# A change to a kernel

A Trainium2 kernel in raw Bass. Each change is traced through the code before it is run; then its result is given, and at the end why.

## The inputs

From the reference program:

~~~python
kernel_name = 'mk_metaformer_d4_conv_nhwc128_r4_2532b5'
~~~

The reference program's inputs, by name, type and shape:

~~~text
x: float32 [1, 128, 128, 32]
L0_conv_ln_in_w: float32 [32]
L0_conv_ln_in_b: float32 [32]
L0_conv_Wga: float32 [32, 32]
L0_conv_bga: float32 [32]
L0_conv_Wla: float32 [32, 32]
L0_conv_bla: float32 [32]
L0_conv_Wgb: float32 [32, 32]
L0_conv_bgb: float32 [32]
L0_conv_Wlb: float32 [32, 32]
L0_conv_blb: float32 [32]
L0_conv_ln_o_w: float32 [32]
L0_conv_ln_o_b: float32 [32]
L0_conv_Wgo: float32 [32, 32]
L0_conv_bgo: float32 [32]
L0_conv_Wlo: float32 [32, 32]
L0_conv_blo: float32 [32]
L0_ffn_gate_w: float32 [16, 32]
L0_ffn_gate_b: float32 [16]
L0_ffn_weight1: float32 [16, 33, 128]
L0_ffn_weight2: float32 [16, 129, 32]
L1_conv_mask: float32 [1, 128, 128]
L1_conv_w_ap: float32 [32, 32]
L1_conv_b_ap: float32 [32]
L1_conv_w_ag: float32 [32, 32]
L1_conv_b_ag: float32 [32]
L1_conv_w_bp: float32 [32, 32]
L1_conv_b_bp: float32 [32]
L1_conv_w_bg: float32 [32, 32]
L1_conv_b_bg: float32 [32]
L1_conv_w_g: float32 [32, 32]
L1_conv_b_g: float32 [32]
L1_conv_w_z: float32 [32, 32]
L1_conv_b_z: float32 [32]
L1_conv_ln_in_w: float32 [32]
L1_conv_ln_in_b: float32 [32]
L1_conv_ln_out_w: float32 [32]
L1_conv_ln_out_b: float32 [32]
L1_ffn_W: float32 [32, 32]
L1_ffn_V: float32 [32, 32]
L1_ffn_gamma: float32 [32]
L1_ffn_beta: float32 [32]
L2_conv_W: float32 [9, 32, 32]
L2_ffn_W: float32 [32, 32]
L2_ffn_V: float32 [32, 32]
L2_ffn_gamma: float32 [32]
L2_ffn_beta: float32 [32]
L3_conv_norm_g: float32 [32]
L3_conv_norm_b: float32 [32]
L3_conv_w1: float32 [32, 64]
L3_conv_b1: float32 [64]
L3_conv_w2: float32 [32, 64]
L3_conv_b2: float32 [64]
L3_conv_wg: float32 [32, 32]
L3_conv_bg: float32 [32]
L3_conv_onorm_g: float32 [32]
L3_conv_onorm_b: float32 [32]
L3_conv_wo: float32 [32, 32]
L3_conv_bo: float32 [32]
L3_ffn_router_w: float32 [32, 8]
L3_ffn_router_b: float32 [8]
L3_ffn_expert_w: float32 [8, 32, 32]
L3_ffn_expert_b: float32 [8, 32]
~~~

## The kernel

This version passes the check below. Parts that the changes do not touch are left out, as marked.

~~~python
from contextlib import ExitStack
import concourse.bass as bass
from concourse import mybir
from concourse.alu_op_type import AluOpType as ALU
F32 = mybir.dt.float32
I32 = mybir.dt.int32
ACT = mybir.ActivationFunctionType
AX = mybir.AxisListType
N = 128
C = 32
G, S = 4, 32
NC = N * C
GC = G * C
BANK = 512
Q = 8
LOADS = 4
SQ = S // Q
E0, K0, H0 = 16, 8, 128
SEG = N // E0
SEGI = N // SEG
SEGT = SEGI * N
E3 = 8
# ... lines 23 to 41 left out
FAR = 1.0e30
# ... lines 43 to 64 left out
        self.name, self.s, self.at = name, {}, {}
        self.src, self.dst, self.scratch = src, dst, scratch
        self.eps, self.e2 = eps, e2
        self.ready = None
        self.function = None
        self.banks_free = []
        self.wbank = self.wcol = 0
def build(nc, x_d, par_d, row_d, mask_d, w1_d, w2_d, w2l_d, out_d):
    with ExitStack() as ctx:
        def sb(name, shape, dt=F32):
            return ctx.enter_context(nc.sbuf_tensor(name, shape, dt))
# ... lines 76 to 78 left out
        XC = sb("x_cols", [N, NC])
        Z = sb("z", [N, NC])
        SQR = sb("squares", [N, NC])
        ZT = sb("z_t", [GC, S, N])
        AB = sb("ab", [N, 2 * NC])
# ... lines 84 to 99 left out
        same16 = sb("same16", [N, SEG, E0])
        shift = sb("shift", [N, N])
        eps = sb("eps", [N, 4])
# ... lines 103 to 112 left out
        gw = sb("gw", [GC, 2, N])
        PSUM = ctx.enter_context(nc.psum_tensor("psum", [N, 8 * BANK], F32))
        def bank(b, cols=BANK, n=1):
            return PSUM[:, b * BANK:b * BANK + (n - 1) * BANK + cols]
# ... lines 117 to 133 left out
        families = {
            "norm": "sum:8 mean:8 centred:8 square:8 sumsq:8 std:8 rstd:8 z:8",
            "turn": "zt_ps:8 zt:8",
            "weights": "w_half:4 w_dve:4 w_pe:1",
            "ones": "one:8",
            "tri": "zt_ps:8 zt:8 proj:32 sig:32 gate_ps:8 gate:8 lin:32 k_ps:8 k_act:4 k_dve:4 kt_ps:8 kt:8"
                   " o_ps:8 o_sq:8 o_sum:8 o_std:8 o_rstd:8 o_rg:8 o_mul:8 xg:8 xb:8 done:8",
            "turn_x": "ps:8 act:4 dve:4",
            "rec": "w_half:2 w_dve:1 w_pe:1 wx_ps:8 wx:8 bn:4 bnc:2 bn_ps:3 std1:1 bnw:5 step_ps:56 step_y0:29 step_y1:29 edge_ps:2"
                   " edge:2 chk:3 chk_ps:1 flag:3 y_ps:8 done:8",
        }
        shared = {}
        def stage(name, kinds, own="", src=None, dst=None, scratch=None, eps=0, e2=0.0):
            L = Stage(name, src, dst, scratch, eps, e2)
            for kind in kinds.split():
                if kind not in shared:
                    shared[kind] = [0, {}]
                    for word in families[kind].split():
                        shared[kind][1][word.split(":")[0]] = sem(f"{kind}_{word.split(':')[0]}")
                before, sems = shared[kind]
                shared[kind][0] += 1
                for word in families[kind].split():
                    key, n = word.split(":")
                    L.s[key], L.at[key] = sems[key], before * int(n)
            for key in own.split():
                L.s[key], L.at[key] = sem(f"{name}_{key}"), 0
            return L
        def wait_all(eng, levels):
            for s, v in levels:
# ... lines 163 to 169 stand in the diff
        v1 = stage("V1", "turn_x", src=XC, dst=XR)
        sc = stage("SC", "norm turn", "pads w_dve w_pool conv row0 row1 kept chk chk_ps flag g_conv g_row0 g_row1"
                   " y_ps done", src=XR, eps=2, e2=0.0)
# ... lines 173 to 186 stand in the diff
        v2.ready = x_done(sc)
        r2.ready = [turned(v2)] * Q
        t3.ready = x_chunks(r2)
        f3.ready = x_chunks(t3)
        for L in (t0, t1, t3, f3):
            L.function = ACT.Sigmoid
        f0.function = ACT.Exp
        r1.banks_free = [(t1.s["o_mul"], t1.at["o_mul"] + S // 4)]
        t3.banks_free = x_done(r2)
        f3.banks_free = [(t3.s["o_mul"], t3.at["o_mul"] + S // 4)]
        def ln_parts():
            return [stats[:, k, :].rearrange("p (q s g) -> p q s g", q=Q, g=G) for k in range(4)]
        def over_c(t):
            return t.unsqueeze(3).to_broadcast([N, SQ, G, C])
        def by_block(t):
            return t[:, 0:NC].rearrange("p (s g c) -> p s g c", g=G, s=S)
        LN_STEPS = Q + 3
        def ln_dve_step(dve, L, u):
            X4 = by_block(L.src) if L is sc else blocks(L.src).rearrange("p g s c -> p s g c")
            Z4, SQ4 = by_block(Z), by_block(SQR)
            SUM, MEAN, SS, RSTD = ln_parts()
            q, before, first = u, u - 1, u - 2
            if 0 <= q < Q:
                wait_all(dve, L.ready[q])
                r = slice(SQ * q, SQ * (q + 1))
                dve.tensor_reduce(SUM[:, q], X4[:, r], AX.X, ALU.add).then_inc(L.s["sum"], 1)
            if 0 <= before < Q:
                dve.wait_ge(L.s["square"], L.at["square"] + before + 1)
                dve.tensor_reduce(SS[:, before], SQ4[:, SQ * before:SQ * (before + 1)], AX.X, ALU.add)\
                    .then_inc(L.s["sumsq"], 1)
            if 0 <= q < Q:
                dve.wait_ge(L.s["sum"], L.at["sum"] + q + 1)
                dve.tensor_scalar(MEAN[:, q], SUM[:, q], 1.0 / C, None, ALU.mult).then_inc(L.s["mean"], 1)
            if 0 <= first < Q:
                dve.wait_ge(L.s["std"], L.at["std"] + first + 1)
                dve.reciprocal(RSTD[:, first], SUM[:, first]).then_inc(L.s["rstd"], 1)
            if 0 <= q < Q:
                dve.wait_ge(L.s["mean"], L.at["mean"] + q + 1)
                dve.tensor_tensor(Z4[:, r], X4[:, r], over_c(MEAN[:, q]), ALU.subtract).then_inc(L.s["centred"], 1)
        def ln_act_step(act, L, u):
# ... lines 227 to 234 left out
            if 0 <= q < Q:
                act.wait_ge(L.s["sumsq"], L.at["sumsq"] + q + 1)
                act.activation(SUM[:, q], SS[:, q], ACT.Sqrt, bias=eps[:, L.eps:L.eps + 1],
                               scale=(1.0 + L.e2) / C).then_inc(L.s["std"], 1)
# ... lines 239 to 241 left out
            if 0 <= q < Q:
# ... lines 243 to 246 left out
                act.activation(dst, bank(q % 2), ACT.Copy).then_inc(L.s["zt"], 1)
        def ln_pool_step(pool, L, u):
            q = u - 2
            if 0 <= q < Q:
# ... lines 251 to 258 left out
                pool.tensor_tensor(Z4[:, r, :, 0:last_c], Z4[:, r, :, 0:last_c], rstd, ALU.mult).then_inc(L.s["z"], 1)
        def ln_dve(dve, L):
            for u in range(LN_STEPS):
                ln_dve_step(dve, L, u)
# ... lines 263 to 277 left out
        def turn_pe(pe, L, b, src, ps="zt_ps", act="zt_act", dve="zt_dve"):
# ... lines 279 to 283 left out
        def turn_copy(eng, L, b, dst, done, ps="zt_ps"):
            eng.wait_ge(L.s[ps], L.at[ps] + b + 1)
            if b % 2:
                eng.tensor_copy(dst, bank(b % 2)).then_inc(L.s[done], 1)
            else:
                eng.activation(dst, bank(b % 2), ACT.Copy).then_inc(L.s[done], 1)
        def block_of(t):
            return lambda s: t[:, s * GC:(s + 1) * GC]
        def turn_z_pe(pe, L, b):
            pe.wait_ge(L.s["z"], L.at["z"] + b + 1)
            if "one" in L.s:
                pe.wait_ge(L.s["one"], L.at["one"] + b + 1)
            if b >= 2:
                pe.wait_ge(L.s["zt"], L.at["zt"] + b - 1)
            for k in range(4):
                m = pe.transpose(bank(b % 2)[:, k * N:(k + 1) * N], block_of(Z)(4 * b + k), ident[:, :])
            m.then_inc(L.s["zt_ps"], 1)
        def turn_all_z_pe(pe, L):
            for b in range(S // 4):
                turn_z_pe(pe, L, b)
        def consts_pool(pool):
# ... lines 305 to 312 left out
            for k, v in enumerate((EPS_C * EPS, EPS, EPS_C)):
                pool.memset(eps[:, k:k + 1], v).then_inc(const_pool, 1)
# ... lines 315 to 317 left out
            pool.memset(gw[:, :, :], 0.0).then_inc(const_pool, 1)
        def consts_dve(dve):
            dve.wait_ge(const_pool, POOL_CONSTS)
            i3 = ident[:, :]
            dve.tensor_reduce(d32[:, :], i3.rearrange("p (g c) -> p c g", g=G), AX.X, ALU.add).then_inc(const_dve, 1)
            dve.tensor_reduce(m4[:, :], i3.rearrange("p (g c) -> p g c", g=G), AX.X, ALU.add).then_inc(const_dve, 1)
            dve.tensor_reduce(d16[:, :], i3.rearrange("p (s e) -> p e s", e=E0), AX.X, ALU.add).then_inc(const_dve, 1)
            dve.tensor_reduce(m8[:, :], i3.rearrange("p (s e) -> p s e", e=E0), AX.X, ALU.add).then_inc(const_dve, 1)
            dve.wait_ge(const_dve, 4)
            g_c = [N, G, C]
            dve.tensor_scalar(cent[:, :].rearrange("p (g c) -> p g c", g=G), m4[:, :].unsqueeze(2).to_broadcast(g_c),
                              -1.0 / C, None, ALU.mult).then_inc(const_dve, 1)
            dve.wait_ge(const_dve, 5)
            dve.tensor_tensor(cent[:, :], cent[:, :], ident[:, :], ALU.add).then_inc(const_dve, 1)
            dve.tensor_scalar(same32[:, :, :], d32[:, :].unsqueeze(1).to_broadcast(g_c), 1.0 / G, None, ALU.mult)\
                .then_inc(const_dve, 1)
            dve.tensor_copy(same16[:, :, :], d16[:, :].unsqueeze(1).to_broadcast([N, SEG, E0])).then_inc(const_dve, 1)
            dve.tensor_copy(e16[:, :, :], d16[0:E0, :].unsqueeze(1).to_broadcast([E0, SEG, E0])).then_inc(const_dve, 1)
            dve.tensor_scalar(fold[:, :].rearrange("p (g c) -> p g c", g=G), m4[:, :].unsqueeze(2).to_broadcast(g_c),
                              d32[:, C - 1:C], -1.0, ALU.mult, ALU.mult).then_inc(const_dve, 1)
            dve.wait_ge(const_dve, 10)
            dve.tensor_tensor(fold[:, :], fold[:, :], ident[:, :], ALU.add).then_inc(const_dve, 1)
# ... lines 340 to 349 left out
        def tri_weights1_dve(dve, L):
            l, sm = L.name, L.s["w_half"]
            dve.tensor_scalar(scaled[l][:, :], pcol(f"{l}_w"), pcol(f"{l}_lnw"), None, ALU.mult).then_inc(sm, 1)
            dve.tensor_scalar(wotmp[l][:, GC:], pcol(f"{l}_wo"), pcol(f"{l}_low"), None, ALU.mult).then_inc(sm, 1)
            dve.tensor_scalar(lnb_at[l][:, :], last[:, :, :].rearrange("p g c -> p (g c)"), pcol(f"{l}_lnb", C), None,
                              ALU.mult).then_inc(sm, 1)
            dve.wait_ge(sm, L.at["w_half"] + 2)
            dve.tensor_tensor(wotmp[l][:, 0:GC].rearrange("p (g c) -> p g c", g=G),
                              wotmp[l][:, GC:].unsqueeze(1).to_broadcast([GC, G, C]),
                              m4[:, :].unsqueeze(2).to_broadcast([GC, G, C]), ALU.mult).then_inc(sm, 1)
        def tri_weights2_dve(dve, L):
            l, sm = L.name, L.s["w_dve"]
            dve.wait_ge(L.s["w_pe"], L.at["w_pe"] + 1)
            w, m = by_groups(bank(L.wbank)[:, 0:5 * C], 5)
            dve.tensor_tensor(wp[l][:, :, :].rearrange("p k (g c) -> p k g c", g=G), w, m, ALU.mult).then_inc(sm, 1)
# ... lines 365 to 367 left out
        def tri_weights_pe(pe, L):
# ... lines 369 to 375 left out
            fold_biases(pe, bank(L.wbank)[:, 0:5 * C], scaled[l][:, :], prow(f"{l}_b"), lnb_at[l][:, :], pcol(f"{l}_w", C))\
                .then_inc(L.s["w_pe"], 1)
        LIN = BANK // 2
        TRI_LN = 5
        KB = [2, 3, 4, 5]
        GB = [6, 7]
        def tri_pe(pe, L):
# ... lines 383 to 406 left out
            pe.wait_ge(L.s["ab" if L is t1 else "lin"], L.at["ab" if L is t1 else "lin"] + S)
            pe.wait_ge(L.s["zt"], L.at["zt"] + S // 4)
# ... lines 409 to 445 left out
        def k_copy(eng, L, b):
            eng.wait_ge(L.s["k_ps"], L.at["k_ps"] + b + 1)
            out = Z[:, :].rearrange("p (s g c) -> p c g s", g=G, c=C)[:, 4 * b:4 * b + 4]
            src = bank(KB[b % 4]).rearrange("p (c g s) -> p c g s", c=4, g=G)
            if b % 2:
                eng.tensor_copy(out, src).then_inc(L.s["k_dve"], 1)
            else:
                eng.activation(out, src, ACT.Copy).then_inc(L.s["k_act"], 1)
        def tri_act(act, L, after):
            for b in range(S // 4):
# ... lines 456 to 462 left out
                act.activation(GATE[:, b * BANK:(b + 1) * BANK], bank(GB[b % 2]), ACT.Sigmoid).then_inc(L.s["gate"], 1)
# ... lines 464 to 473 left out
            def out_deviation(b):
                act.wait_ge(L.s["o_sum"], L.at["o_sum"] + b + 1)
                act.activation(stats[:, 0, 16 * b:16 * b + 16], stats[:, 2, 16 * b:16 * b + 16], ACT.Sqrt,
                               bias=eps[:, 1:2], scale=1.0 / C).then_inc(L.s["o_std"], 1)
            for t in range(TRI_LN + LN_STEPS if after else S // 4 + 2):
                if t < S // 4:
                    act.wait_ge(L.s["kt_ps"], L.at["kt_ps"] + t + 1)
                    act.activation(ZT[:, 4 * t:4 * t + 4, :], bank(t % 2), ACT.Copy).then_inc(L.s["kt"], 1)
# ... lines 482 to 487 left out
        def tri_dve(dve, L, after, between={}):
            to_ab = AB[:, :].rearrange("p (a c g s) -> p a g s c", a=2, c=C, g=G)
            for s in range(S):
# ... lines 491 to 501 left out
                dve.tensor_tensor(dst, lin, sig, ALU.mult).then_inc(L.s["lin"], 1)
# ... lines 503 to 512 left out
            def out_inverse(b):
                dve.wait_ge(L.s["o_std"], L.at["o_std"] + b + 1)
                dve.reciprocal(stats[:, 3, 16 * b:16 * b + 16], stats[:, 0, 16 * b:16 * b + 16]).then_inc(L.s["o_rstd"], 1)
            def out_gate(b):
                dve.wait_ge(L.s["o_rg"], L.at["o_rg"] + b + 1)
                if b >= 2:
                    dve.wait_ge(L.s["done"], L.at["done"] + b - 1)
# ... lines 520 to 531 left out
        def tri_pool(pool, L, after):
# ... lines 533 to 556 left out
            for t in range(TRI_LN + LN_STEPS if after else S // 4 + 4):
                b = t - 3
                if 0 <= b < S // 4:
                    pool.wait_ge(L.s["o_rstd"], L.at["o_rstd"] + b + 1)
                    g = GATE[:, b * BANK:(b + 1) * BANK].rearrange("p (n c) -> p n c", c=C)
                    pool.tensor_tensor(g, g, stats[:, 3, 16 * b:16 * b + 16].unsqueeze(2).to_broadcast([N, 16, C]),
                                       ALU.mult).then_inc(L.s["o_rg"], 1)
                b = t - 4
                if 0 <= b < S // 4:
                    pool.wait_ge(L.s["o_mul"], L.at["o_mul"] + b + 1)
                    pool.tensor_tensor(X4[:, :, 4 * b:4 * b + 4, :].rearrange("p g s c -> p s g c"),
                                       XB[:, b * BANK:(b + 1) * BANK].rearrange("p (s g c) -> p s g c", s=4, g=G),
                                       TMP[:, b % 2, 0:BANK].rearrange("p (s g c) -> p s g c", s=4, g=G), ALU.add)\
                        .then_inc(L.s["done"], 1)
                if after:
                    ln_pool_step(pool, after, t - TRI_LN)
        def turn_x_pe(pe, V):
            src = V.src[:, :].rearrange("p (n c) -> p c n", c=C)
            wait_all(pe, V.ready)
            for b in range(C // 4):
                if b >= 4:
                    pe.wait_ge(V.s["dve" if b % 2 else "act"], V.at["dve" if b % 2 else "act"] + b // 2 - 1)
                for k in range(4):
                    m = pe.transpose(bank(b % 4)[:, k * N:(k + 1) * N], src[:, 4 * b + k, :], ident[:, :])
                m.then_inc(V.s["ps"], 1)
        def turn_x_copy(eng, V, odd):
            dst = V.dst[:, :].rearrange("p (n c) -> p c n", c=C)
            for b in range(odd, C // 4, 2):
                eng.wait_ge(V.s["ps"], V.at["ps"] + b + 1)
                src = bank(b % 4).rearrange("p (c n) -> p c n", c=4)
                if odd:
                    eng.tensor_copy(dst[:, 4 * b:4 * b + 4, :], src).then_inc(V.s["dve"], 1)
                else:
                    eng.activation(dst[:, 4 * b:4 * b + 4, :], src, ACT.Copy).then_inc(V.s["act"], 1)
        LOG = AB[:, 0:SEGT + K0]
        REPL = AB[:, SEGT + K0:2 * (SEGT + K0)]
        PROB = SQR[:, 0:SEGT]
# ... lines 594 to 599 stand in the diff
        pool32 = sb("pool32", [N, C])
        w1 = sb("w1", [C + 1, E0, H0])
        w2 = sb("w2", [H0, E0, C])
        w2l = sb("w2l", [C, E0])
        hid = sb("hid", [N, 2, E0])
        o2 = sb("o2", [C, SEG, E0])
        outm = sb("outm", [N, SEG, C])
        def f0_weights_dve(dve):
            v = gw[:, :, :].rearrange("p q (b r e) -> p q b r e", b=G, r=2)
            for q in range(2):
                dve.tensor_tensor(v[:, q, :, q, :], pcol("gate").unsqueeze(1).to_broadcast([GC, G, E0]),
# ... lines 611 to 624 stand in the diff
                              start=True, stop=True)
            m.then_inc(L.s["cand_ps"], 1)
            pe.wait_ge(L.s["fin"], L.at["fin"] + 4)
            pe.matmul(bank(7)[:, 0:SEG * K0 + 1], e16[:, :, :], cand[:, 3, :], start=True, stop=True)\
# ... lines 629 to 637 stand in the diff
                    pe.wait_ge(L.s["wt_dve" if b % 2 else "wt_act"], L.at["wt_dve" if b % 2 else "wt_act"] + b // 2)
                for k in range(4):
# ... lines 640 to 651 stand in the diff
            pe.wait_ge(L.s["pad"], L.at["pad"] + 2)
            pe.wait_ge(par_in, PAR_LOADS)
            for e in range(E0):
                m = pe.matmul(bank(6)[:, 288 + e:289 + e], w1[:, e, :], hid[0:C + 1, 0, e:e + 1], start=True, stop=True)
            m.then_inc(L.s["h_ps"], 1)
            pe.wait_ge(L.s["h"], L.at["h"] + 1)
            for e in range(E0):
                m = pe.matmul(bank(6)[0:C, 320 + e:321 + e], w2[:, e, :], hid[:, 1, e:e + 1], start=True, stop=True)
            m.then_inc(L.s["o_ps"], 1)
            pe.wait_ge(L.s["plt"], L.at["plt"] + 2)
            pe.matmul(bank(6)[:, 352:352 + C], o2[:, :, :], ident[0:C, 0:C], start=True, stop=True).then_inc(L.s["outm_ps"], 1)
            pe.wait_ge(L.s["outm"], L.at["outm"] + 1)
            for V in (t1, t3):
                pe.wait_ge(V.s["w_dve"], V.at["w_dve"] + TRI_W)
            for b in range(SEGI // 2):
                if b >= 4:
                    pe.wait_ge(L.s["done"], L.at["done"] + b - 3)
                for k in range(2):
                    i = 2 * b + k
                    m = pe.matmul(bank(b % 4)[:, k * SEG * C:(k + 1) * SEG * C], WGT[:, i * N:(i + 1) * N],
                                  outm[:, :, :], start=True, stop=True)
                m.then_inc(L.s["y_ps"], 1)
        def f0_act(act):
            L = f0
            for b in range(4):
# ... lines 677 to 684 stand in the diff
                act.wait_ge(L.s["wt_ps"], L.at["wt_ps"] + b + 1)
                act.activation(WT[:, 4 * b:4 * b + 4, :], bank(b % 2), ACT.Copy).then_inc(L.s["wt_act"], 1)
            act.wait_ge(L.s["h_ps"], L.at["h_ps"] + 1)
            act.activation(hid[:, 1, :], bank(6)[:, 288:288 + E0], ACT.Gelu).then_inc(L.s["h"], 1)
        def f0_pool(pool):
            pool.memset(LOG[:, SEGT:], -FAR).then_inc(f0.s["pad"], 1)
            pool.wait_ge(f0.s["pad"], 1)
            pool.memset(hid[C:C + 1, 0, :], 1.0).then_inc(f0.s["pad"], 1)
# ... lines 693 to 701 stand in the diff
            dve.wait_ge(L.s["cand"], L.at["cand"] + 1)
            dve.max(cand[:, 1, 0:K0], cand[:, 0, 0:nk]).then_inc(L.s["fin"], 1)
            dve.wait_ge(L.s["fin"], L.at["fin"] + 1)
            dve.match_replace(out=cand[:, 2, 0:nk], in_to_replace=cand[:, 1, 0:K0], in_values=cand[:, 0, 0:nk],
                              imm_value=-3.0 * FAR).then_inc(L.s["fin"], 1)
            dve.wait_ge(L.s["fin"], L.at["fin"] + 2)
            dve.tensor_tensor(cand[:, 3, 0:nk], cand[:, 2, 0:nk], cand[:, 0, 0:nk], ALU.not_equal).then_inc(L.s["fin"], 1)
            dve.tensor_copy(cand[:, 3, nk:nk + 1], cand[:, 1, 0:1]).then_inc(L.s["fin"], 1)
            dve.wait_ge(L.s["mk_ps"], L.at["mk_ps"] + 1)
# ... lines 711 to 718 stand in the diff
            dve.tensor_scalar(top[:, 3, :], top[:, 1, :], -1.0, FAR, ALU.add, ALU.mult).then_inc(L.s["sel"], 1)
            dve.wait_ge(L.s["sel"], L.at["sel"] + 3)
            dve.tensor_tensor(top[:, 4, :], top[:, 2, :], top[:, 3, :], ALU.add).then_inc(L.s["sel"], 1)
            dve.wait_ge(L.s["sel"], L.at["sel"] + 4)
# ... lines 723 to 742 stand in the diff
            dve.wait_ge(L.s["plt_ps"], L.at["plt_ps"] + 1)
            dve.tensor_copy(hid[0:C, 0, :], bank(6)[0:C, 264:264 + E0]).then_inc(L.s["plt"], 1)
            dve.wait_ge(L.s["o_ps"], L.at["o_ps"] + 1)
# ... lines 746 to 752 stand in the diff
                dve.wait_ge(L.s["y_ps"], L.at["y_ps"] + b + 1)
                for k in range(2):
                    x = xi[:, 2 * b + k]
# ... lines 756 to 761 stand in the diff
        bns = sb("bns", [GC, 8, 6])
        mv = sb("mv", [GC, 12])
        flag_f = sb("flag_f", [1, 2])
        flag_i = sb("flag_i", [1, 1], I32)
        wbn = sb("wbn", [GC, GC])
        wbnt = sb("wbnt", [GC, GC])
        rec_w = {}
        for L in (r1, r2):
            rec_w[L.name] = {k: sb(f"{L.name}_{k}", [GC, GC]) for k in ("wbd", "wraw", "vt")}
            rec_w[L.name] |= {"wbn": wbn, "wbnt": wbnt}
        def rec_weights1_dve(dve, L):
            W = rec_w[L.name]
            for name, key in (("W", "wbd"), ("VT", "vt")):
                dve.tensor_tensor(W[key][:, :].rearrange("p (g c) -> p g c", g=G),
                                  pcol(f"{L.name}_{name}").unsqueeze(1).to_broadcast([GC, G, C]),
                                  m4[:, :].unsqueeze(2).to_broadcast([GC, G, C]), ALU.mult).then_inc(L.s["w_half"], 1)
        def rec_weights2_dve(dve, L):
            dve.wait_ge(L.s["w_pe"], L.at["w_pe"] + 1)
            dve.tensor_copy(rec_w[L.name]["wraw"][:, :], bank(L.wbank)[:, L.wcol:L.wcol + GC]).then_inc(L.s["w_dve"], 1)
        def rec_weights_pe(pe, L):
            pe.wait_ge(L.s["w_half"], L.at["w_half"] + 2)
            pe.transpose(bank(L.wbank)[:, L.wcol:L.wcol + GC], rec_w[L.name]["wbd"][:, :], ident[:, :])\
                .then_inc(L.s["w_pe"], 1)
        ztk = ZT[:, :, :].rearrange("p s f -> p (s f)")
# ... lines 786 to 791 left out
        def rec_pe(pe, L):
            W = rec_w[L.name]
            pe.wait_ge(L.s["w_dve"], L.at["w_dve"] + 1)
            for b in range(-1, 8):
# ... lines 796 to 799 left out
                if b == 0:
                    wait_all(pe, L.banks_free)
                pe.wait_ge(L.s["zt"], L.at["zt"] + b + 1)
# ... lines 803 to 850 left out
            for b in range(S // 4):
                if b >= 4:
                    pe.wait_ge(L.s["done"], L.at["done"] + b - 3)
# ... lines 854 to 857 left out
        def rec_act(act, L):
            act.wait_ge(L.s["bnc"], L.at["bnc"] + 1)
            act.activation(mv[:, 6:7], mv[:, 5:6], ACT.Sqrt, bias=eps[:, 1:2]).then_inc(L.s["std1"], 1)
            warm_table(act, ACT.Sigmoid)
            act.wait_ge(L.s["bnw"], L.at["bnw"] + 3)
            bias = mv[:, 9:10]
            for first, steps, before in ROUNDS:
                with act.Fori(0, steps // 2) as pair:
                    for k in range(2):
                        for h in range(STREAMS):
                            act.wait_ge(L.s["step_ps"], pair * 4 + (L.at["step_ps"] + 2 * (before + k) + h + 1))
                            act.activation(chunks(Y, pair * 2 + (first + k + 1), h), bank(2 * h + k, NS), ACT.Sigmoid,
                                           bias=bias).then_inc(L.s[f"step_y{h}"], 1)
            act.wait_ge(L.s["flag"], L.at["flag"] + 3)
            differs = act.value_load(flag_i[0:1, 0:1], min_val=0, max_val=1)
            with act.If(differs != 0):
                with act.Fori(0, GENERAL_ROUNDS) as r:
                    with act.Fori(0, CHUNK // 2) as pair:
                        for k in range(2):
                            for h in range(STREAMS):
                                act.wait_ge(L.s["g_ps"], r * (2 * CHUNK) + pair * 4 + (L.at["g_ps"] + 2 * k + h + 1))
                                act.activation(chunks(Y, pair * 2 + (k + 1), h), bank(2 * h + k, NS), ACT.Sigmoid,
                                               bias=bias).then_inc(L.s[f"g_y{h}"], 1)
        def rec_pool(pool, L):
            pool.wait_ge(L.s["z"], L.at["z"] + Q)
# ... lines 883 to 891 left out
        def rec_dve(dve, L, after):
# ... lines 893 to 900 left out
            dve.tensor_tensor(mv[:, 2:3], mv[:, 0:1], bank(6, 1), ALU.subtract).then_inc(L.s["bn"], 1)
            dve.wait_ge(L.s["bn"], L.at["bn"] + 2)
            dve.tensor_tensor(mv[:, 3:4], mv[:, 2:3], mv[:, 2:3], ALU.mult).then_inc(L.s["bn"], 1)
            dve.wait_ge(L.s["bn"], L.at["bn"] + 3)
            dve.tensor_tensor(mv[:, 4:5], mv[:, 3:4], mv[:, 1:2], ALU.add).then_inc(L.s["bn"], 1)
# ... lines 906 to 908 left out
            dve.reciprocal(mv[:, 7:8], mv[:, 6:7]).then_inc(L.s["bnw"], 1)
            dve.wait_ge(L.s["bnw"], L.at["bnw"] + 1)
            dve.tensor_tensor(mv[:, 8:9], mv[:, 7:8], pcol(f"{L.name}_gamma"), ALU.mult).then_inc(L.s["bnw"], 1)
            dve.wait_ge(L.s["bnw"], L.at["bnw"] + 2)
            dve.tensor_tensor(mv[:, 11:12], bank(6, 1), mv[:, 8:9], ALU.mult).then_inc(L.s["bnc"], 1)
            dve.wait_ge(L.s["bnc"], L.at["bnc"] + 2)
            dve.tensor_tensor(mv[:, 9:10], pcol(f"{L.name}_beta"), mv[:, 11:12], ALU.subtract).then_inc(L.s["bnw"], 1)
            dve.tensor_scalar(W["wbn"][:, :], W["wbd"][:, :], mv[:, 8:9], None, ALU.mult).then_inc(L.s["bnw"], 1)
# ... lines 917 to 925 left out
            dve.tensor_tensor(old[:, 1, :], old[:, 0, :], starts, ALU.subtract).then_inc(L.s["chk"], 1)
# ... lines 927 to 939 left out
            for b in range(1 + LN_STEPS if after else S // 4):
                if b < S // 4:
                    dve.wait_ge(L.s["y_ps"], L.at["y_ps"] + b + 1)
                    x = X4[:, :, 4 * b:4 * b + 4, :].rearrange("p g s c -> p s g c")
                    dve.tensor_tensor(x, x, bank(4 + b % 4).rearrange("p (s g c) -> p s g c", s=4, g=G), ALU.add)\
                        .then_inc(L.s["done"], 1)
# ... lines 946 to 955 left out
        def scan_weights_pool(pool):
            pool.memset(toep[:, :, :, :], 0.0).then_inc(sc.s["w_dve"], 1)
            pool.wait_ge(sc.s["w_dve"], sc.at["w_dve"] + 1)
# ... lines 959 to 971 left out
        def scan_pool(pool):
            L = sc
            pool.wait_ge(L.s["z"], L.at["z"] + Q)
            pool.memset(SCN[:, 0, :], 0.0).then_inc(L.s["pads"], 1)
            pool.memset(SCN[:, 1:, 0:ROWB:ROWB - 1], 0.0).then_inc(L.s["pads"], 1)
            pool.wait_ge(L.s["zt"], L.at["zt"] + NB // 4)
# ... lines 978 to 980 left out
        def scan_pe(pe):
# ... lines 982 to 1015 left out
            for b in range(NB // 4):
# ... lines 1017 to 1019 left out
                if b >= 4:
                    pe.wait_ge(L.s["done"], L.at["done"] + b - 3)
# ... lines 1022 to 1025 left out
        def scan_dve(dve):
            L = sc
            dve.wait_ge(L.s["zt"], L.at["zt"] + NB // 4)
# ... lines 1029 to 1064 left out
            for b in range(NB // 4):
                dve.wait_ge(L.s["y_ps"], L.at["y_ps"] + b + 1)
                x = XR[:, b * BANK:(b + 1) * BANK]
                dve.tensor_tensor(x, x, bank(4 + b % 4), ALU.add).then_inc(L.s["done"], 1)
        wr = sb("wr", [GC, G, E3])
        we = sb("we", [GC, E3, G, C])
        rank = sb("rank", [N, E3])
        NE = N * E3
        RT = [AB[:, k * NE:(k + 1) * NE].rearrange("p (n e) -> p n e", e=E3) for k in range(8)]
        M1, M2, R1M, R2M, DIF, W1S, W2S = (SQR[:, k * N:(k + 1) * N] for k in range(7))
        HALF = Z[:, 0:2 * BANK].rearrange("p (h f) -> p h f", h=2)
        F3_COLS = E3 + E3 * C
        def f3_weights_pool(pool):
            for e in range(E3):
                pool.memset(rank[:, e:e + 1], float(E3 - e)).then_inc(f3.s["rank"], 1)
        def f3_weights_dve(dve):
            L = f3
            dve.wait_ge(L.s["w_pe"], L.at["w_pe"] + 1)
            src = bank(L.wbank)
            dve.tensor_tensor(wr[:, :, :], src[:, 0:E3].unsqueeze(1).to_broadcast([GC, G, E3]),
                              m4[:, :].unsqueeze(2).to_broadcast([GC, G, E3]), ALU.mult).then_inc(L.s["w_dve"], 1)
            w, m = by_groups(src[:, E3:F3_COLS], E3)
            dve.tensor_tensor(we[:, :, :, :], w, m, ALU.mult).then_inc(L.s["w_dve"], 1)
        def f3_weights_pe(pe):
            a, b = PAR["router"][0], ROW["router_b"][0]
            fold_biases(pe, bank(f3.wbank)[:, 0:F3_COLS], par[:, a:a + F3_COLS], row[0:1, b:b + F3_COLS])\
# ... lines 1091 to 1105 stand in the diff
                if s >= 3:
                    pe.wait_ge(L.s["e_mul"], L.at["e_mul"] + s - 2)
                for h in range(2):
                    o = bank(2 + 2 * (s % 3) + h)
                    e = slice(4 * h, 4 * h + 4)
                    m = pe.matmul(o, ZT[:, s, :], we[:, e, :, :], start=True, stop=True)
                m.then_inc(L.s["e_ps"], 1)
        def f3_act(act):
            L = f3
            act.wait_ge(L.s["rt_ps"], L.at["rt_ps"] + 1)
            act.activation(RT[0].rearrange("p n e -> p (n e)"), bank(2, n=2), ACT.Copy).then_inc(L.s["rt"], 1)
            act.wait_ge(L.s["diff"], L.at["diff"] + 1)
            act.activation(W1S, DIF, ACT.Sigmoid).then_inc(L.s["sg"], 1)
            act.activation(W2S, DIF, ACT.Sigmoid, scale=-1.0).then_inc(L.s["sg"], 1)
        def f3_dve(dve):
            L = f3
            n = [0]
            sm = L.s["top"]
            def then(ins):
                n[0] += 1
                ins.then_inc(sm, 1)
                dve.wait_ge(sm, n[0])
            def per_e(t):
                return t.unsqueeze(2).to_broadcast([N, N, E3])
# ... lines 1130 to 1149 stand in the diff
                if s >= 2:
                    dve.wait_ge(L.s["e_half"], L.at["e_half"] + s - 1)
                o = (2 + 2 * (s % 3)) * BANK
                dve.tensor_tensor(TMP[:, s % 2, :].rearrange("p (e g c) -> p e g c", e=E3, g=G),
                                  PSUM[:, o:o + 2 * BANK].rearrange("p (e g c) -> p e g c", e=E3, g=G),
                                  wts[:, s].unsqueeze(3).to_broadcast([N, E3, G, C]), ALU.mult).then_inc(L.s["e_mul"], 1)
            def total(s):
                dve.wait_ge(L.s["e_half"], L.at["e_half"] + s + 1)
                dve.tensor_reduce(GATE[:, s * GC:(s + 1) * GC],
                                  HALF[:, s % 2, :].rearrange("p (e f) -> p f e", e=E3 // 2), AX.X, ALU.add)\
                    .then_inc(L.s["e_sum"], 1)
            for s in range(S + 1):
                if s < S:
                    weigh(s)
                if s >= 1:
# ... lines 1165 to 1170 stand in the diff
                    pool.wait_ge(L.s["e_mul"], L.at["e_mul"] + s + 1)
                    if s >= 2:
                        pool.wait_ge(L.s["e_sum"], L.at["e_sum"] + s - 1)
                    pool.tensor_tensor(HALF[:, s % 2, :], TMP[:, s % 2, 0:BANK], TMP[:, s % 2, BANK:], ALU.add)\
                        .then_inc(L.s["e_half"], 1)
                if s >= 1 and s % 4 == 0:
                    b = s // 4 - 1
                    pool.wait_ge(L.s["e_sum"], L.at["e_sum"] + s)
                    x = X4[:, :, 4 * b:4 * b + 4, :].rearrange("p g s c -> p s g c")
                    pool.tensor_tensor(x, x, GATE[:, b * BANK:(b + 1) * BANK].rearrange("p (s g c) -> p s g c", s=4, g=G),
                                       ALU.add).then_inc(L.s["done"], 1)
        for L, b, col in ((t0, 2, 0), (t1, 2, 0), (t3, 3, 0), (f3, 4, 0), (r1, 5, 0), (r2, 5, GC)):
            L.wbank, L.wcol = b, col
        def later_weights_pe(pe):
            tri_weights_pe(pe, t1)
# ... lines 1186 to 1189 left out
        def later_weights_dve(dve):
            tri_weights2_dve(dve, t1)
# ... lines 1192 to 1197 left out
        def _(sp):
# ... lines 1199 to 1211 left out
            for b in range(S // 4):
                sp.wait_ge(f3.s["done"], f3.at["done"] + b + 1)
# ... lines 1214 to 1236 left out
        def _(act):
# ... lines 1238 to 1240 left out
            ln_act(act, f0)
            f0_act(act)
            ln_act(act, t1)
            tri_act(act, t1, r1)
# ... lines 1245 to 1251 left out
            tri_act(act, t3, f3)
            f3_act(act)
        @block.vector
        def _(dve):
            consts_dve(dve)
            ln_dve_step(dve, t0, 0)
            dve.wait_ge(par_first, PAR_FIRST)
            tri_weights1_dve(dve, t0)
            for u in range(1, LN_STEPS):
                ln_dve_step(dve, t0, u)
                if u == 1:
                    tri_weights2_dve(dve, t0)
            tri_dve(dve, t0, None, {
                4: lambda dve: tri_weights1_dve(dve, t1), 8: lambda dve: tri_weights1_dve(dve, t3), 12: lambda dve: rec_weights1_dve(dve, r1),
                16: lambda dve: rec_weights1_dve(dve, r2), 20: f0_weights_dve})
# ... lines 1267 to 1273 stand in the diff
            ln_dve(dve, sc)
            scan_dve(dve)
            turn_x_copy(dve, v2, 1)
            ln_dve(dve, r2)
            rec_dve(dve, r2, t3)
            tri_dve(dve, t3, f3)
            f3_dve(dve)
        @block.tensor
        def _(pe):
# ... lines 1283 to 1287 left out
            tri_pe(pe, t1)
# ... lines 1289 to 1295 left out
def packed(inputs, np):
# ... lines 1297 to 1301 left out
    L0, L1, L3, F0, F3 = "L0_conv_", "L1_conv_", "L3_conv_", "L0_ffn_", "L3_ffn_"
# ... lines 1303 to 1344 left out
~~~

## The check

Each version is built for the chip and then run in the instruction-level simulator with its race detector on. The run must end, and the outputs must be finite and agree with the reference within bounds. A version can fail by a data race, a semaphore race, a deadlock, NaN or inf, wrong values, a read of memory that it has not written, or a refusal by the build. The simulator fills memory that was never written with NaN and refuses most reads of bytes that still belong to an earlier tile.

## Change 1, to the kernel above

~~~diff
--- before.py
+++ after.py
@@ -163,7 +163,7 @@
                 eng.wait_ge(s, v)
         t0 = stage("L0", "norm weights ones tri", "at_ps at_act at_dve", src=XR, scratch=XC, eps=0, e2=EPS)
         v0 = stage("V0", "turn_x", src=XR, dst=XC)
-        f0 = stage("F0", "norm turn", "w_dve lg_ps lg_act pad top cand_ps cand fin mk_ps mk sel exp tot_ps tot w wt_ps"
+        f0 = stage("F0", "norm turn", "w_dve lg_ps lg_act pad best top neg cand_ps cand fin mk_ps mk sel exp esum tot_ps tot w wt_ps"
                    " wt_act wt_dve pool_ps pl plt_ps plt h_ps h o_ps outm_ps outm y_ps done", src=XC, eps=1, e2=0.0)
         t1 = stage("L1", "norm weights ones tri", "ab", src=XC, scratch=XR, eps=0, e2=EPS)
         r1 = stage("R1", "norm turn rec", "g_ps g_y0 g_y1 g_edge_ps g_edge", src=XC, eps=1, e2=0.0)
@@ -173,14 +173,14 @@
         v2 = stage("V2", "turn_x", src=XR, dst=XC)
         r2 = stage("R2", "norm turn rec", "g_ps g_y0 g_y1 g_edge_ps g_edge", src=XC, eps=1, e2=0.0)
         t3 = stage("L3", "norm weights ones tri", src=XC, scratch=XR, eps=0, e2=EPS)
-        f3 = stage("F3", "norm ones turn", "w_dve w_pe rank rt_ps rt top diff sg e_ps e_mul e_half e_sum done", src=XC, eps=1, e2=0.0)
+        f3 = stage("F3", "norm ones turn", "w_dve w_pe rank hot rt_ps rt top diff sg e_ps e_mul e_half e_sum done", src=XC, eps=1, e2=0.0)
         x_done = lambda L: [(L.s["done"], L.at["done"] + S // 4)]
         x_chunks = lambda L: [[(L.s["done"], L.at["done"] + q + 1)] for q in range(Q)]
         turned = lambda L: [(L.s["act"], L.at["act"] + 4), (L.s["dve"], L.at["dve"] + 4)]
         t0.ready = X_LOADED
         v0.ready = x_done(t0)
         f0.ready = [turned(v0)] * Q
-        t1.ready = [[(f0.s["done"], SEGI // 2)]] * Q
+        t1.ready = [[(f0.s["done"], min(2 * (q % 4) + 2 + SEGI * (q // 4), SEGI // 2))] for q in range(Q)]
         r1.ready = x_chunks(t1)
         v1.ready = x_done(r1)
         sc.ready = [turned(v1)] * Q
@@ -594,6 +594,7 @@
         WGT = SQR[:, SEGT:2 * SEGT]
         WT = GATE[:, 0:SEGI * N].rearrange("p (i f) -> p i f", i=SEGI)
         PM = TMP[:, 0, 0:SEG * C].rearrange("p (s c) -> p s c", s=SEG)
+        best = sb("best", [N, 4 * K0])
         top = sb("top", [N, 6, K0])
         cand = sb("cand", [E0, 4, SEG * K0 + 1])
         small = sb("small", [N, 16])
@@ -611,14 +612,16 @@
                                   m4[:, :].unsqueeze(2).to_broadcast([GC, G, E0]), ALU.mult).then_inc(f0.s["w_dve"], 1)
         def f0_pe(pe):
             L = f0
-            turn_all_z_pe(pe, L)
-            pe.wait_ge(L.s["zt"], L.at["zt"] + S // 4)
             pe.wait_ge(L.s["w_dve"], L.at["w_dve"] + 2)
-            for b in range(4):
-                for q in range(2):
-                    m = pe.matmul(bank(2 + b), gw[:, q, :], ZT[:, 16 * q + 4 * b:16 * q + 4 * b + 4, :],
-                                  start=(q == 0), stop=(q == 1))
-                m.then_inc(L.s["lg_ps"], 1)
+            for b in range(-1, S // 4):
+                if b + 1 < S // 4:
+                    turn_z_pe(pe, L, b + 1)
+                if b >= 0:
+                    q, r = b // 4, b % 4
+                    pe.wait_ge(L.s["zt"], L.at["zt"] + b + 1)
+                    m = pe.matmul(bank(2 + r), gw[:, q, :], ZT[:, 4 * b:4 * b + 4, :], start=(q == 0), stop=(q == 1))
+                    if q == 1:
+                        m.then_inc(L.s["lg_ps"], 1)
             pe.wait_ge(L.s["top"], L.at["top"] + 1)
             for s in range(SEG):
                 m = pe.matmul(bank(6)[0:E0, s * K0:(s + 1) * K0], ident[:, s * E0:(s + 1) * E0], top[:, 0, :],
@@ -629,9 +632,13 @@
                 .then_inc(L.s["mk_ps"], 1)
             pe.wait_ge(L.s["lg_act"], L.at["lg_act"] + 4)
             later_weights_pe(pe)
-            pe.wait_ge(L.s["exp"], L.at["exp"] + 1)
-            pe.matmul(bank(6)[:, 256:257], same16[:, :, :], small[:, 1:2], start=True, stop=True)\
-                .then_inc(L.s["tot_ps"], 1)
+            zi = Z[:, :].rearrange("p (r i g c) -> p i g r c", r=2, i=SEGI, g=G)
+            def pool_rows(b):
+                name = "wt_dve" if b % 2 else "wt_act"
+                pe.wait_ge(L.s[name], L.at[name] + b // 2 + 1)
+                for i in range(4 * b, 4 * b + 4):
+                    m = pe.matmul(bank(7)[:, 128:128 + SEG * C], WT[:, i, :], zi[:, i], start=(i == 0), stop=(i == SEGI - 1))
+                return m
             pe.wait_ge(L.s["w"], L.at["w"] + 1)
             for b in range(SEGI // 4):
                 if b >= 2:
@@ -640,12 +647,13 @@
                     i = 4 * b + k
                     m = pe.transpose(bank(b % 2)[:, k * N:(k + 1) * N], WGT[:, i * N:(i + 1) * N], ident[:, :])
                 m.then_inc(L.s["wt_ps"], 1)
-            pe.wait_ge(L.s["wt_act"], L.at["wt_act"] + 2)
-            pe.wait_ge(L.s["wt_dve"], L.at["wt_dve"] + 2)
-            zi = Z[:, :].rearrange("p (r i g c) -> p i g r c", r=2, i=SEGI, g=G)
-            for i in range(SEGI):
-                m = pe.matmul(bank(7)[:, 128:128 + SEG * C], WT[:, i, :], zi[:, i], start=(i == 0), stop=(i == SEGI - 1))
-            m.then_inc(L.s["pool_ps"], 1)
+                if b == 1:
+                    pe.wait_ge(L.s["esum"], L.at["esum"] + 1)
+                    pe.matmul(bank(6)[:, 256:257], same16[:, :, :], small[:, 4:5], start=True, stop=True)\
+                        .then_inc(L.s["tot_ps"], 1)
+                if b >= 1:
+                    pool_rows(b - 1)
+            pool_rows(SEGI // 4 - 1).then_inc(L.s["pool_ps"], 1)
             pe.wait_ge(L.s["pl"], L.at["pl"] + 2)
             pe.matmul(bank(6)[0:C, 264:264 + E0], pool32[:, :], d16[:, :], start=True, stop=True).then_inc(L.s["plt_ps"], 1)
             pe.wait_ge(L.s["plt"], L.at["plt"] + 1)
@@ -677,8 +685,11 @@
                 act.wait_ge(L.s["lg_ps"], L.at["lg_ps"] + b + 1)
                 act.activation(LOG[:, b * BANK:(b + 1) * BANK], bank(2 + b), ACT.Identity, bias=pcol("gate_b"))\
                     .then_inc(L.s["lg_act"], 1)
+            act.wait_ge(L.s["neg"], L.at["neg"] + 1)
+            act.activation(PROB, LOG[:, 0:SEGT], ACT.Exp, bias=small[:, 0:1], accum_out=small[:, 1:2])\
+                .then_inc(L.s["exp"], 1)
             act.wait_ge(L.s["mk"], L.at["mk"] + 2)
-            act.activation(PROB, LOG[:, 0:SEGT], ACT.Exp, bias=small[:, 0:1], accum_out=small[:, 1:2])\
+            act.activation(small[:, 3:4], small[:, 6:7], ACT.Exp, bias=top[:, 0, 0:1], scale=-1.0)\
                 .then_inc(L.s["exp"], 1)
             warm_table(act, ACT.Gelu)
             for b in range(0, SEGI // 4, 2):
@@ -693,9 +704,14 @@
             pool.wait_ge(f0.s["pad"], 2)
         def f0_dve(dve):
             L = f0
-            dve.wait_ge(L.s["lg_act"], L.at["lg_act"] + 4)
+            for b in range(4):
+                dve.wait_ge(L.s["lg_act"], L.at["lg_act"] + b + 1)
+                dve.max(best[:, b * K0:(b + 1) * K0], LOG[:, b * BANK:(b + 1) * BANK]).then_inc(L.s["best"], 1)
+            dve.wait_ge(L.s["best"], L.at["best"] + 4)
+            dve.max(top[:, 0, :], best[:, :]).then_inc(L.s["top"], 1)
+            dve.wait_ge(L.s["top"], L.at["top"] + 1)
+            dve.tensor_scalar(small[:, 0:1], top[:, 0, 0:1], -1.0, None, ALU.mult).then_inc(L.s["neg"], 1)
             dve.wait_ge(L.s["pad"], L.at["pad"] + 2)
-            dve.max(top[:, 0, :], LOG[:, 0:SEGT]).then_inc(L.s["top"], 1)
             dve.wait_ge(L.s["cand_ps"], L.at["cand_ps"] + 1)
             nk = SEG * K0
             dve.tensor_copy(cand[:, 0, 0:nk], bank(6)[0:E0, 0:nk]).then_inc(L.s["cand"], 1)
@@ -711,8 +727,8 @@
             seg = TMP[:, 1, 0:nk].rearrange("p (s k) -> p s k", s=SEG)
             dve.tensor_tensor(seg, bank(7, nk).rearrange("p (s k) -> p s k", s=SEG),
                               m8[:, :].unsqueeze(2).to_broadcast([N, SEG, K0]), ALU.mult).then_inc(L.s["mk"], 1)
-            dve.tensor_scalar(small[:, 0:1], bank(7)[:, nk:nk + 1], -1.0, None, ALU.mult).then_inc(L.s["mk"], 1)
-            dve.wait_ge(L.s["mk"], L.at["mk"] + 2)
+            dve.tensor_copy(small[:, 6:7], bank(7)[:, nk:nk + 1]).then_inc(L.s["mk"], 1)
+            dve.wait_ge(L.s["mk"], L.at["mk"] + 1)
             dve.tensor_reduce(top[:, 1, :], seg.rearrange("p s k -> p k s"), AX.X, ALU.add).then_inc(L.s["sel"], 1)
             dve.wait_ge(L.s["sel"], L.at["sel"] + 1)
             dve.tensor_tensor(top[:, 2, :], top[:, 1, :], top[:, 0, :], ALU.mult).then_inc(L.s["sel"], 1)
@@ -723,20 +739,25 @@
             dve.match_replace(out=REPL, in_to_replace=top[:, 4, :], in_values=LOG, imm_value=-3.0 * FAR)\
                 .then_inc(L.s["sel"], 1)
             dve.wait_ge(L.s["sel"], L.at["sel"] + 5)
-            dve.tensor_tensor(WGT, REPL[:, 0:SEGT], LOG[:, 0:SEGT], ALU.not_equal).then_inc(L.s["sel"], 1)
-            dve.wait_ge(L.s["tot_ps"], L.at["tot_ps"] + 1)
-            dve.reciprocal(small[:, 2:3], bank(6)[:, 256:257]).then_inc(L.s["tot"], 1)
-            dve.wait_ge(L.s["tot"], L.at["tot"] + 1)
-            dve.wait_ge(L.s["sel"], L.at["sel"] + 6)
-            dve.scalar_tensor_tensor(out=WGT, in0=WGT, scalar=small[:, 2:3], in1=PROB, op0=ALU.mult, op1=ALU.mult)\
+            dve.wait_ge(L.s["exp"], L.at["exp"] + 1)
+            dve.scalar_tensor_tensor(out=WGT, in0=REPL[:, 0:SEGT], scalar=-2.0 * FAR, in1=PROB, op0=ALU.is_lt, op1=ALU.mult)\
                 .then_inc(L.s["w"], 1)
+            dve.wait_ge(L.s["exp"], L.at["exp"] + 2)
+            dve.tensor_tensor(small[:, 4:5], small[:, 1:2], small[:, 3:4], ALU.mult).then_inc(L.s["esum"], 1)
             for b in range(1, SEGI // 4, 2):
                 dve.wait_ge(L.s["wt_ps"], L.at["wt_ps"] + b + 1)
                 dve.tensor_copy(WT[:, 4 * b:4 * b + 4, :], bank(b % 2)).then_inc(L.s["wt_dve"], 1)
+                if b == 1:
+                    dve.wait_ge(L.s["tot_ps"], L.at["tot_ps"] + 1)
+                    dve.reciprocal(small[:, 2:3], bank(6)[:, 256:257]).then_inc(L.s["tot"], 1)
+                    dve.wait_ge(L.s["tot"], L.at["tot"] + 1)
+                    dve.tensor_tensor(small[:, 5:6], small[:, 2:3], small[:, 3:4], ALU.mult).then_inc(L.s["tot"], 1)
             later_weights_dve(dve)
             dve.wait_ge(L.s["pool_ps"], L.at["pool_ps"] + 1)
             own = m8[:, :].unsqueeze(2).to_broadcast([N, SEG, C])
-            dve.tensor_tensor(PM, bank(7)[:, 128:128 + SEG * C].rearrange("p (s c) -> p s c", s=SEG), own, ALU.mult)\
+            dve.wait_ge(L.s["tot"], L.at["tot"] + 2)
+            dve.scalar_tensor_tensor(out=PM, in0=bank(7)[:, 128:128 + SEG * C].rearrange("p (s c) -> p s c", s=SEG),
+                                     scalar=small[:, 5:6], in1=own, op0=ALU.mult, op1=ALU.mult)\
                 .then_inc(L.s["pl"], 1)
             dve.wait_ge(L.s["pl"], L.at["pl"] + 1)
             dve.tensor_reduce(pool32[:, :], PM.rearrange("p s c -> p c s"), AX.X, ALU.add).then_inc(L.s["pl"], 1)
@@ -746,7 +767,8 @@
             dve.tensor_tensor(o2[:, :, :], bank(6)[0:C, 320:320 + E0].unsqueeze(1).to_broadcast([C, SEG, E0]),
                               w2l[:, :].unsqueeze(1).to_broadcast([C, SEG, E0]), ALU.add).then_inc(L.s["plt"], 1)
             dve.wait_ge(L.s["outm_ps"], L.at["outm_ps"] + 1)
-            dve.tensor_tensor(outm[:, :, :], bank(6)[:, 352:352 + C].unsqueeze(1).to_broadcast([N, SEG, C]), own, ALU.mult)\
+            dve.scalar_tensor_tensor(out=outm[:, :, :], in0=bank(6)[:, 352:352 + C].unsqueeze(1).to_broadcast([N, SEG, C]),
+                                     scalar=small[:, 5:6], in1=own, op0=ALU.mult, op1=ALU.mult)\
                 .then_inc(L.s["outm"], 1)
             xi = XC[:, :].rearrange("p (s i c) -> p i s c", s=SEG, i=SEGI)
             for b in range(SEGI // 2):
@@ -756,6 +778,10 @@
                     i = dve.tensor_tensor(x, x, bank(b % 4)[:, k * SEG * C:(k + 1) * SEG * C]
                                           .rearrange("p (s c) -> p s c", s=SEG), ALU.add)
                 i.then_inc(L.s["done"], 1)
+                if b % 2:
+                    ln_dve_step(dve, t1, b // 2)
+            for u in range(SEGI // 4, LN_STEPS):
+                ln_dve_step(dve, t1, u)
         Y = AB[:, 0:NC + 1]
         starts = Y[:, 0:NC:CHUNK]
         old = sb("old", [GC, 2, NCH])
@@ -1091,15 +1117,21 @@
                 .then_inc(f3.s["w_pe"], 1)
         def f3_pe(pe):
             L = f3
-            turn_all_z_pe(pe, L)
             pe.wait_ge(L.s["w_dve"], L.at["w_dve"] + 2)
-            pe.wait_ge(L.s["zt"], L.at["zt"] + S // 4)
-            wait_all(pe, L.banks_free)
-            for b in range(2):
-                for k in range(16):
-                    m = pe.matmul(bank(2 + b)[:, k * G * E3:(k + 1) * G * E3], ZT[:, 16 * b + k, :], wr[:, :, :],
+            def route(b):
+                pe.wait_ge(L.s["zt"], L.at["zt"] + b + 1)
+                for s in range(4 * b, 4 * b + 4):
+                    m = pe.matmul(bank(2 + s // 16)[:, s % 16 * G * E3:(s % 16 + 1) * G * E3], ZT[:, s, :], wr[:, :, :],
                                   start=True, stop=True)
-            m.then_inc(L.s["rt_ps"], 1)
+                return m
+            for b in range(S // 4):
+                turn_z_pe(pe, L, b)
+                if b == 6:
+                    wait_all(pe, L.banks_free)
+                    for a in range(b):
+                        route(a)
+            route(6)
+            route(7).then_inc(L.s["rt_ps"], 1)
             for s in range(S):
                 if s == 0:
                     pe.wait_ge(L.s["rt"], L.at["rt"] + 1)
@@ -1130,20 +1162,21 @@
             ranks = rank[:, :].unsqueeze(1).to_broadcast([N, N, E3])
             dve.wait_ge(L.s["rank"], L.at["rank"] + E3)
             dve.wait_ge(L.s["rt"], L.at["rt"] + 1)
-            def choose(logits, m, rm, hot):
+            def choose(logits, m, rm, hot, second=False):
                 then(dve.tensor_reduce(m, logits, AX.X, ALU.max))
+                if second:
+                    dve.tensor_tensor(DIF, M1, M2, ALU.subtract).then_inc(L.s["diff"], 1)
                 then(dve.tensor_tensor(hot, logits, per_e(m), ALU.is_equal))
                 then(dve.tensor_tensor(hot, hot, ranks, ALU.mult))
                 then(dve.tensor_reduce(rm, hot, AX.X, ALU.max))
                 then(dve.tensor_tensor(hot, hot, per_e(rm), ALU.is_equal))
             choose(RT[0], M1, R1M, RT[1])
             then(dve.scalar_tensor_tensor(out=RT[2], in0=RT[1], scalar=-FAR, in1=RT[0], op0=ALU.mult, op1=ALU.add))
-            choose(RT[2], M2, R2M, RT[3])
-            dve.tensor_tensor(DIF, M1, M2, ALU.subtract).then_inc(L.s["diff"], 1)
+            choose(RT[2], M2, R2M, RT[3], second=True)
             dve.wait_ge(L.s["sg"], L.at["sg"] + 2)
-            then(dve.tensor_tensor(RT[1], RT[1], per_e(W1S), ALU.mult))
             then(dve.tensor_tensor(RT[3], RT[3], per_e(W2S), ALU.mult))
-            then(dve.tensor_tensor(RT[4], RT[1], RT[3], ALU.add))
+            dve.wait_ge(L.s["hot"], L.at["hot"] + 1)
+            then(dve.tensor_tensor(RT[4], RT[5], RT[3], ALU.add))
             wts = RT[4].rearrange("p (s g) e -> p s e g", g=G)
             def weigh(s):
                 dve.wait_ge(L.s["e_ps"], L.at["e_ps"] + s + 1)
@@ -1165,6 +1198,8 @@
                     total(s - 1)
         def f3_pool(pool):
             L = f3
+            pool.wait_ge(L.s["sg"], L.at["sg"] + 1)
+            pool.tensor_tensor(RT[5], RT[1], W1S.unsqueeze(2).to_broadcast([N, N, E3]), ALU.mult).then_inc(L.s["hot"], 1)
             X4 = blocks(XC)
             for s in range(S + 1):
                 if s < S:
@@ -1267,7 +1302,6 @@
             turn_x_copy(dve, v0, 1)
             ln_dve(dve, f0)
             f0_dve(dve)
-            ln_dve(dve, t1)
             tri_dve(dve, t1, r1)
             rec_dve(dve, r1, None)
             turn_x_copy(dve, v1, 1)
~~~

### Trace

1. The diff, in order.
   - Stage words: F0 gains `best neg esum`, F3 gains `hot`.
   - `t1.ready` becomes per chunk.
   - New buffer `best` [128, 32].
   - `f0_pe`: logits interleaved with turns (banks 0-5); pooling interleaved with the WT turns; total taken from `small[:, 4:5]` (banks 6, 7).
   - `f0_act`: `PROB` uses the local maximum; a second Exp writes `small[:, 3:4]`.
   - `f0_dve`: four partial `max`, `neg`, `small[:, 6:7]`, the `is_lt` weight, `esum`, `small[:, 5:6]`, scaled PM and outm, and t1's LN inside the y loop.
   - `f3_pe`: routing by blocks, banks 2 and 3.
   - `f3_dve` and `f3_pool`: earlier `DIF`, RT[5] on Pool.
   - The `ln_dve(dve, t1)` call is removed.

2. Semaphores. Shared kinds hold 8+2+3+1+22+3+20 = 59. F0 owns 32, and with the other own lists the stages stay below the 256 on the core, of which some are reserved. Each new word is a stage's own, so its base is 0. `best` adds 128 bytes per partition.

3. Logits. Do the split accumulations survive? b=0: q=0, r=0, `ZT[:, 0:4]`, bank 2, start. b=3: bank 5, `ZT[:, 12:16]`. b=4: q=1, r=0, `ZT[:, 16:20]`, bank 2, stop, `lg_ps` 1. b=7: bank 5, `lg_ps` 4. The slices equal the old `16*q + 4*b`. The Trainium skill says that a start clears bits only in its own bank; turns use banks 0 and 1, so bank 2's bits last. Bank 2 was v0's copy source; `zt`≥1 follows from chunk 0's ready wait `turned(v0)`, which is every v0 copy. Closed.

4. Maxima. ACT writes LOG chunk b and increments `lg_act`; DVE waits b+1 and writes `best[:, 8b:8b+8]`. After `best`≥4 the max over 32 written values gives the same top 8. `neg` follows `top`≥1. The first Exp waits `neg`, which implies all four LOG chunks. PROB lies in SQR 0-2047, whose sumsq reads DVE finished before. The pad wait still precedes `match_replace`.

5. Arithmetic. `small[:,3] = exp(local - M)`, since `small[:,6]` holds M and scale is -1. `small[:,1]*small[:,3]` summed by `same16` is the total. Factor `small[:,5] = small[:,3]/total` belongs to partition (segment, e). Pooling outputs sit on that partition, and outm is the y matmul's contraction side on that same partition, so scaling PM and outm once each equals scaling WGT. The mask: replaced entries are -3e30, below -2e30; real logits are above it. This gives 1*PROB or 0. Operands: one PSUM tensor, one SBUF tensor and a [128,1] scalar, legal on Vector.

6. Does the weaker wait `mk`≥1 suffice? The reduce reads only `seg`, the first increment. ACT's second Exp waits `mk`≥2, after the copy. `exp`≥1 covers PROB, `exp`≥2 covers columns 1 and 3. `sel` now ends at 5 and no printed wait asks 6.

7. PE/DVE handshakes.
   - PE b=0 fills bank 0, `wt_ps` 1. b=1 fills bank 1, `wt_ps` 2, waits `esum` (DVE issues it before its wt loop), increments `tot_ps`, then pools rows 0-3 on `wt_act`≥1.
   - b=2 needs `wt_act`≥1; rows 4-7 need `wt_dve`≥1, which DVE gives before its `tot_ps` wait.
   - b=3 needs `wt_dve`≥1; rows 8-11 need `wt_act`≥2; the last rows need `wt_dve`≥2.
   - No cycle. Bank 7 keeps one open group; the total uses bank 6. DVE's reciprocal reads bank 6 before PE's next write there, which waits `pl`≥2. PM waits `tot`≥2.

8. t1 chunks. Thresholds: q=0→2, 1→4, 2→6, 3→8, 4-7→min(18..24, 8)=8. Chunk q holds n = 32g+4q..4q+3, and n = 16*seg+i, so i = 4(q%4)..+3, from b up to 2(q%4)+1. The threshold 2(q%4)+2 is exact. DVE calls step b//2 after b = 1, 3, 5, 7, then 4..10: all 11 steps once.

9. Does t1's LN overwrite anything the y matmuls read? WGT is SQR 2048-4095. Square chunk q covers 512q..512q+511, so only q≥4 touches WGT, and those wait `done` 8. Chunks 0-3 cover PROB, finished with `w`. Z was last read by pooling, covered by `pool_ps`. `outm` is separate. GATE is untouched by LN.

10. Could PE's first t1 turns hit a PSUM bank that DVE still reads for y? Bank 0 is last read at b=4, bank 1 at b=5. z chunk 0 needs `rstd` 1, issued in step 2, after b=5's adds. Vector is FIFO by the Trainium skill, and `rstd` 1 follows that work. Banks 0 and 1 are clear.

11. Banks 2 and 3 are last read at b=6 and 7. t1's projections need `zt`≥1 from ACT. The zt copy's step offset is left out. With `LN_STEPS = Q + 3` and the last DVE/Pool work at u-2, the extra step fits zt at u-3; ACT then has earlier work that needs DVE's step 3, which stands after b=7's adds. The printed lines show no route around that, though the lines are hidden and some risk remains.

12. Deadlock in the y loop? Step 1 after b=3 waits `square` 1; ACT has finished Gelu, since `o_ps` came after `h`, and its next work is `ln_act` for t1. Step 2 waits `std` 1, fed by step 1's `sumsq`. PE's y matmuls wait only on `done`. It ends.

13. f3 routing. PE turns b=0..6, waits `o_mul`, then routes 0-5: s=0..15 in bank 2, 16..23 in bank 3, 32 columns each. Turn 7 needs `zt`≥6, available. Routes 6 and 7 wait `zt` 7 and 8, then `rt_ps`. All 32 slots are written before ACT's copy.

14. f3 weights. DIF is taken after M2's reduction has been waited for. `sg`≥1 gives W1S; RT[1] is final since the first `choose`, and its in-place multiply is gone. Pool writes RT[5] (AB 5120-6143), otherwise unused here; DVE waits `hot`≥1 before the sum. Pool's later `e_mul` waits follow that, so no cycle. W1S broadcast is [N, N, E3], SBUF only, legal on Pool.

15. Weighing. The riskiest new accesses are t1's squares over WGT, closed by `min(..., SEGI // 2)`, and PE's early reuse of banks 0-3, closed for 0 and 1 by the place of step 2 and for 2 and 3 by the likely ACT order. Values and counts agree everywhere traced. The forecast is a pass, the residual being a race on banks 2 or 3.

Verdict before the run: it passes the check (chance of passing: 85 in 100).

### Result

The version passed the check.

## Why change 1 passed

A near version failed with a data race:

~~~text
PsumBankConflict: PSUM bank conflict (core 0): Activation READ(psum) and the earlier DVE READ(psum) both use PSUM bank 7, partitions 0-31, and nothing orders them: the earlier instruction is DVE instruction #193 and engine Activation is only synchronized with DVE instructions through #192.
Prior Instruction I-2483 : DVE TensorTensor wait:S[F0_mk_ps]>=1 out=[dt.float32@tmp_set+1024:[[2048, 128], [1, 64]]] in=[dt.float32@psum_set+3584:[[4096, 128], [1, 64]], dt.float32@m8_set:[[8, 128], [1, 8], [0, 8]]] op=AluOpType.mult  update:S[F0_mk]++1
[cut]
~~~

From that version to this one (the hunks that bear on the fault; 3 others are left out):

~~~diff
--- before.py
+++ after.py
@@ -689,6 +689,6 @@
             act.activation(PROB, LOG[:, 0:SEGT], ACT.Exp, bias=small[:, 0:1], accum_out=small[:, 1:2])\
                 .then_inc(L.s["exp"], 1)
-            act.wait_ge(L.s["mk_ps"], L.at["mk_ps"] + 1)
-            act.activation(small[:, 3:4], bank(7)[:, SEG * K0:SEG * K0 + 1], ACT.Exp, bias=top[:, 0, 0:1], scale=-1.0)\
+            act.wait_ge(L.s["mk"], L.at["mk"] + 2)
+            act.activation(small[:, 3:4], small[:, 6:7], ACT.Exp, bias=top[:, 0, 0:1], scale=-1.0)\
                 .then_inc(L.s["exp"], 1)
             warm_table(act, ACT.Gelu)
@@ -728,4 +728,5 @@
             dve.tensor_tensor(seg, bank(7, nk).rearrange("p (s k) -> p s k", s=SEG),
                               m8[:, :].unsqueeze(2).to_broadcast([N, SEG, K0]), ALU.mult).then_inc(L.s["mk"], 1)
+            dve.tensor_copy(small[:, 6:7], bank(7)[:, nk:nk + 1]).then_inc(L.s["mk"], 1)
             dve.wait_ge(L.s["mk"], L.at["mk"] + 1)
             dve.tensor_reduce(top[:, 1, :], seg.rearrange("p s k -> p k s"), AX.X, ALU.add).then_inc(L.s["sel"], 1)
~~~

The easiest place to break is the read of the global maximum from PSUM bank 7. DVE reads columns 0 to `nk` for `seg` after `mk_ps`. In the near version ACT read column 64 of the same bank after only `act.wait_ge(L.s["mk_ps"], ...)`, so both engines were released by one increment and nothing ordered them. The message names this pair: Activation and DVE reads of bank 7, with ACT synchronized only through DVE #192 and the `TensorTensor` being #193. Disjoint columns do not help. The Trainium skill's PSUM page states that two engines may not access one bank and quadrant at once, reads against reads included, and the checker's message names the same unit, bank 7 on partitions 0-31.

Here DVE is the only one of the two that reads the bank. It runs `dve.tensor_copy(small[:, 6:7], bank(7)[:, nk:nk + 1])` after the `seg` product, and ACT waits `mk` at 2 and takes `small[:, 6:7]` from SBUF. `mk` at 2 stands behind both DVE reads of bank 7. PE's next writes there, in `pool_rows`, wait `wt_act` at 1, which ACT raises only after that second Exp. The near version would be exposed to `PSUM_COLLISION` on a chip; that is not run.

The trace in hindsight. The forecast was right. Step 6 decided the place where the near version broke: ACT waits `mk` at 2, "after the copy", and reads columns of `small`. It argued from data readiness and did not state that two readers of bank 7 would conflict, so it reached the protection without naming the hazard. Step 8 recounts correctly: thresholds 2, 4, 6, 8, then 8 for the rest, with 11 LN steps each called once. Step 11 rested on left-out lines and a guess about ACT's order; in the simulator the pass settles its doubt about banks 2 and 3.

To carry over. When a change lets a second engine read a value straight from PSUM, check every other engine's access to that bank released by the same semaphore, reads and disjoint columns included, and look for a wait that orders them.
